# A change to a kernel

A Trainium2 kernel in raw Bass. Each change is traced through the code before it is run; then its result is given, and at the end why.

## The inputs

From the reference program:

~~~python
kernel_name = 'mk_conv_preact_d2_conv_nchw256_c097e9'
~~~

The reference program's inputs, by name, type and shape:

~~~text
x: float32 [4, 256, 64, 64]
L0_conv_cfc: float32 [256, 2]
L0_conv_theta_w: float32 [128, 256]
L0_conv_theta_b: float32 [128]
L0_conv_phi_w: float32 [128, 256]
L0_conv_phi_b: float32 [128]
L0_conv_g_w: float32 [128, 256]
L0_conv_g_b: float32 [128]
L0_conv_out_w: float32 [256, 128]
L0_conv_out_b: float32 [256]
L1_conv_w_qkv: float32 [768, 256]
L1_conv_w_out: float32 [256, 256]
L1_conv_b_out: float32 [256]
L1_conv_g: float32 [256]
~~~

## The kernel

This version passes the check below. Parts that the changes do not touch are left out, as marked.

~~~python
from contextlib import ExitStack
import concourse.bass as bass
from concourse import mybir
ALU = mybir.AluOpType
ACT = mybir.ActivationFunctionType
F32 = mybir.dt.float32
F32R = mybir.dt.float32r
AX = mybir.AxisListType
P = 128
N, C, L = 4, 256, 4096
KT = C // P
CH = C // 2
CK = 512
NCK = L // CK
QT = CK // P
NQ = 4
QW = L // NQ
JQ = QW // P
JT = L // P
GROUPS = 32
GC = C // GROUPS
# ... lines 22 to 27 left out
N_PAR = 13
def nonlocal_block(nc, x, par, wth, wph, wg, wout, x1):
    ctx = ExitStack()
    with ctx:
        def sb(name, shape, dt=F32):
            return ctx.enter_context(nc.sbuf_tensor(name, shape, dt))
        def sem(name):
            return ctx.enter_context(nc.semaphore(name))
        probs = sb("probs", [P, QT * NQ, QW])
        phi_h = sb("phi_h", [P, L], F32R)
        phi_l = sb("phi_l", [P, L], F32R)
        gT_h = sb("gT_h", [P, JT, P], F32R)
        gT_l = sb("gT_l", [P, JT, P], F32R)
        xs = sb("xs", [P, KT, L])
        pT_h = sb("pT_h", [P, 4, CK], F32R)
        pT_l = sb("pT_l", [P, 4, CK], F32R)
        th_h = sb("th_h", [P, CK], F32R)
        th_l = sb("th_l", [P, CK], F32R)
# ... lines 46 to 52 stand in the diff
        wph_h = sb("wph_h", [P, KT, CH], F32R)
# ... lines 54 to 60 stand in the diff
        grp = sb("grp", [P, P])
        tick = sb("tick", [P, 3])
        bst = sb("bst", [P, KT, NCK, 6])
        mv = sb("mv", [P, KT, 2])
        me = sb("me", [P, 2, KT])
        gs = sb("gs", [P, 2, KT])
        sm = sb("sm", [P, 12, KT])
        ab = sb("ab", [P, 3, KT])
        mx = sb("mx", [P, QT, NQ])
        nm = sb("nm", [P, QT])
        den = sb("den", [P, 2, QT, NQ])
        dsum = sb("dsum", [P, 2, QT])
        def of_phi(buf, i):
            return buf[:, i * KT * CK:(i + 1) * KT * CK].rearrange("p (k c) -> p k c", k=KT)
        def of_gT(buf, i):
            tiles = KT * QT
            return buf[:, i * tiles:(i + 1) * tiles, :].rearrange("p (k t) q -> p k (t q)", k=KT)
        def of_pT(buf, i):
            return buf[:, KT * i:KT * (i + 1), :]
        s_h = [of_phi(phi_h, 2), of_phi(phi_h, 3), of_phi(phi_l, 2), of_phi(phi_l, 3),
               of_phi(phi_h, 3), of_pT(pT_h, 0), of_pT(pT_h, 1), of_gT(gT_l, 3)]
        s_l = [of_gT(gT_h, 0), of_gT(gT_h, 1), of_gT(gT_l, 2), of_gT(gT_l, 3),
# ... lines 83 to 88 stand in the diff
        w_loaded = sem("w_loaded")
        x_piece = [sem(f"x_piece{i}") for i in range(PIECES)]
        x_loaded = sem("x_loaded")
        sq_loaded = sem("sq_loaded")
        res_loaded = sem("res_loaded")
        res_free = sem("res_free")
        consts = sem("consts")
        const_step = sem("const_step")
        gp_done = sem("gp_done")
        stats = sem("stats")
        step = sem("step")
        root = sem("root")
        ab_ready = sem("ab_ready")
        wh_ready = sem("wh_ready")
        wl_ready = sem("wl_ready")
        s_ready = sem("s_ready")
# ... lines 105 to 111 left out
        phih_ready = sem("phih_ready")
        g_turned = sem("g_turned")
        gTh_ready = sem("gTh_ready")
        gTl_ready = sem("gTl_ready")
        scored = sem("scored")
        a_used = sem("a_used")
        negmax = sem("negmax")
        exped = sem("exped")
        t_ready = sem("t_ready")
        t_used = sem("t_used")
        pTh_ready = sem("pTh_ready")
        th_mm = sem("th_mm")
        thh_ready = sem("thh_ready")
        thl_ready = sem("thl_ready")
        out_mm = sem("out_mm")
# ... lines 127 to 132 stand in the diff
        def a_idx(n, b, t, c):
            return n * A_IMG + NCK + b * A_BLOCK + t * NQ + c
        def a_tail(n, b):
            behind_scores = 0 if isinstance(b, int) and b == NCK - 1 else QT * NQ
            return n * A_IMG + NCK + (b + 1) * A_BLOCK + behind_scores
        def read(uses):
            return uses + 2
        T_STAGE = JT + 1
        T_IMG = NCK * T_STAGE
        T_INV = JT
        assert T_STAGE % 3 == 0
        def t_base(n, b):
            return n * T_IMG + b * T_STAGE
        def used(uses):
            return uses + 3
        def turned(c):
            return psO[:, :] if c % 2 == 0 else psT[:, 1, :]
        def out_tile(k, has_th):
            return psA[:, 1, k * CK:(k + 1) * CK] if has_th else psA[:, k, 0:CK]
        def cell(par, t, q):
            return probs[:, (t * NQ + q) if par == 0 else (q * NQ + t), :]
        x_v = x.rearrange("n (k p) l -> n p k l", p=P)
        x1_v = x1.rearrange("n (k p) l -> n p k l", p=P)
        block = ctx.enter_context(nc.Block())
        @block.sync
        def _(sp):
            for i in range(PIECES):
                cols = slice(i * (L // PIECES), (i + 1) * (L // PIECES))
                sp.dma_start(xs[:, :, cols], x_v[0, :, :, cols]).then_inc(x_piece[i], 16)
# ... lines 162 to 168 stand in the diff
                sp.dma_start(res[:], x_v[n, :, :, bass.ds(b * CK, CK)]).then_inc(res_loaded, 16)
                if has_th:
                    sp.wait_ge(th_mm, n * NCK + b + 2)
                    sp.dma_start(sq[:], x_v[n, :, :, bass.ds((b + 2) * CK, CK)]).then_inc(sq_loaded, 16)
                sp.wait_ge(a_used, read(a_tail(n, b) + 2))
                sp.dma_start(x1_v[n, :, :, bass.ds(b * CK, CK)], res[:]).then_inc(res_free, 16)
            def load_x(n):
                for k in range(KT):
                    sp.dma_start(xs[:, k, :], x_v[n, :, k, :]).then_inc(x_loaded, 16)
            def image(n, last):
                sp.dma_start(sq[:], x_v[n, :, :, 0:CK]).then_inc(sq_loaded, 16)
                sp.wait_ge(th_mm, n * NCK + 1)
                sp.dma_start(sq[:], x_v[n, :, :, CK:2 * CK]).then_inc(sq_loaded, 16)
                sp.wait_ge(phi_mm, (n + 1) * NCK)
                if last:
                    sp.sem_inc(x_loaded, 16 * KT)
                else:
                    load_x(n + 1)
                with sp.Fori(0, (NCK - 2) // 2) as pair:
                    for e in range(2):
                        stage(n, pair * 2 + e, True)
                stage(n, NCK - 2, False)
                stage(n, NCK - 1, False)
            with sp.Fori(0, N - 1) as n:
                image(n, False)
            image(N - 1, True)
            sp.wait_ge(res_free, 16 * (N * NCK + 1))
# ... lines 196 to 202 stand in the diff
            pool.memset(grp[:], 1.0 / GC).then_inc(const_step, 1)
            pool.wait_ge(const_step, 2)
            pool.affine_select(out=ident[:], in_=ident[:], compare_op=ALU.not_equal, fill=1.0, base=0,
                               pattern=[[-1, P]], channel_multiplier=1).then_inc(consts, 1)
            gv = grp[:].rearrange("p (a c) -> p a c", c=GC)
            pool.affine_select(out=gv, in_=gv, compare_op=ALU.is_ge, fill=0.0, base=0,
                               pattern=[[-GC, P // GC], [0, GC]], channel_multiplier=1).then_inc(const_step, 1)
            pool.wait_ge(const_step, 3)
            pool.affine_select(out=gv, in_=gv, compare_op=ALU.is_ge, fill=0.0, base=GC - 1,
                               pattern=[[GC, P // GC], [0, GC]], channel_multiplier=-1).then_inc(consts, 1)
            def carry(i):
                pool.tensor_tensor(tick[:, i:i + 1], ab[:, 0, 0:1], ab[:, 0, 0:1], ALU.add)
            def s_block(n, b):
                pool.wait_ge(sq_loaded, 16 * (n * NCK + b + 1))
                carry(0)
                for k in range(KT):
                    ins = pool.tensor_scalar(sq[:, k, :], sq[:, k, :], ab[:, 0, k:k + 1], ab[:, 1, k:k + 1],
                                             ALU.mult, ALU.add)
                ins.then_inc(sq_ready, 1)
            def s_chunk(n, c):
                cols = slice(c * CK, (c + 1) * CK)
                for k in range(KT):
# ... lines 225 to 230 stand in the diff
                for k in range(KT):
                    ins = pool.tensor_scalar(res[:, k, :], res[:, k, :], ab[:, 2, k:k + 1], ab[:, 1, k:k + 1],
                                             ALU.mult, ALU.add)
# ... lines 234 to 239 stand in the diff
                s_chunk(n, 0)
                s_chunk(n, 1)
            first_chunks(0)
            with pool.Fori(0, N) as n:
                for c in range(2, NCK):
                    s_chunk(n, c)
                    if c == 3:
                        s_block(n, 0)
                s_block(n, 1)
                with pool.Fori(0, (NCK - 2) // 2) as pair:
                    for e in range(2):
                        stage(n, pair * 2 + e, True)
                stage(n, NCK - 2, False)
                stage(n, NCK - 1, False)
                first_chunks(n + 1)
        @block.tensor
        def _(pe):
            pe.wait_ge(consts, 3)
            pe.wait_ge(w_loaded, 80)
            def three_pass(out, lh, ll, rh, rl, start, stop):
                pe.matmul(out, lh, rh, start=start, stop=False)
                pe.matmul(out, ll, rh, start=False, stop=False)
                return pe.matmul(out, lh, rl, start=False, stop=stop)
            def theta(n, b, out):
                pe.wait_ge(sq_ready, n * NCK + b + 1)
                for k in range(KT):
                    ins = pe.matmul(out, wth_s[:, k, :], sq[:, k, :], start=(k == 0), stop=(k == KT - 1))
                ins.then_inc(th_mm, 1)
            def scores(n, b, t, c):
                pe.wait_ge(a_used, read(a_idx(n, b, t, c) - 1))
                for h in range(2):
                    cols = slice(c * QW + h * CK, c * QW + (h + 1) * CK)
                    q = slice(t * P, (t + 1) * P)
                    ins = three_pass(psA[:, c % 2, h * CK:(h + 1) * CK], th_h[:, q], th_l[:, q],
                                     phi_h[:, cols], phi_l[:, cols], True, True)
                ins.then_inc(scored, 1)
            def turn(n, b, e, par, j):
                base = t_base(n, b)
                if j % JQ == 0:
                    pe.wait_ge(exped, (n * NCK + b + 1) * QT * NQ - NQ + j // JQ + 1)
                pe.wait_ge(t_used, used(base + j - 2))
                for t in range(QT):
                    ins = pe.transpose(psT[:, j % 3, t * P:(t + 1) * P],
                                       cell(par, t, j // JQ)[:, (j % JQ) * P:(j % JQ + 1) * P], ident[:])
                ins.then_inc(t_ready, 1)
            def weigh(n, b, j):
                pe.wait_ge(t_used, used(t_base(n, b) + j + 1))
                s = j % 4
                ins = three_pass(psO[:, :], gT_h[:, j, :], gT_l[:, j, :], pT_h[:, s, :], pT_l[:, s, :],
# ... lines 289 to 295 left out
            def stage(n, b, e, par, has_a, has_th):
                base = t_base(n, b)
                for j in range(1, JQ):
                    turn(n, b, e, par, j)
                    if j >= 2:
                        weigh(n, b, j - 2)
                for t in range(QT - 1):
                    for c in range(NQ):
                        if has_a:
                            scores(n, b + 1, t, c)
                        elif (t, c) == (1, 0):
                            group_means(n + 1)
                        for j in range(JQ * (t + 1) + 2 * c, JQ * (t + 1) + 2 * c + 2):
                            turn(n, b, e, par, j)
                            weigh(n, b, j - 2)
                pe.wait_ge(dg_ready, n * NCK + b + 1)
                pe.wait_ge(t_used, used(base + T_INV - 2))
                pe.matmul(psT[:, T_INV % 3, :], ones[:], dg_h[:].rearrange("p t q -> p (t q)"),
                          start=True, stop=False)
                pe.matmul(psT[:, T_INV % 3, :], ones[:], dg_l[:].rearrange("p t q -> p (t q)"),
                          start=False, stop=True).then_inc(t_ready, 1)
                if has_a:
                    scores(n, b + 1, QT - 1, 0)
                weigh(n, b, JT - 2)
                if has_a:
                    scores(n, b + 1, QT - 1, 1)
                    scores(n, b + 1, QT - 1, 2)
                weigh(n, b, JT - 1)
                if has_a:
                    scores(n, b + 1, QT - 1, 3)
                tail = a_tail(n, b)
# ... lines 327 to 341 stand in the diff
            pe.wait_ge(wh_ready, 1)
            pe.wait_ge(wl_ready, 1)
            with pe.Fori(0, N) as n:
                for c in range(NCK + 1):
                    if c == 3:
                        theta(n, 0, psT[:, 0, :])
                    if c < NCK:
                        pe.wait_ge(sh_ready, n * NCK + c + 1)
                        pe.wait_ge(sl_ready, n * NCK + c + 1)
                        pe.wait_ge(a_used, read(n * A_IMG + c - 1))
                        for w_h, w_l, half, done in ((wg_h, wg_l, 1, g_mm), (wph_h, wph_l, 0, phi_mm)):
                            for k in range(KT):
                                ins = three_pass(psA[:, c % 2, half * CK:(half + 1) * CK], w_h[:, k, :], w_l[:, k, :],
                                                 s_h[c][:, k, :], s_l[c][:, k, :], k == 0, k == KT - 1)
                            ins.then_inc(done, 1)
                    if c >= 1:
# ... lines 358 to 360 left out
                        for t in range(QT):
                            ins = pe.transpose(turned(c - 1)[:, t * P:(t + 1) * P],
                                               probs[:, (c - 1) % 2, t * P:(t + 1) * P], ident[:])
# ... lines 364 to 372 left out
                with pe.Fori(0, (NCK - 2) // 2) as pair:
                    for e in range(2):
                        stage(n, pair * 2 + e, 0, e, True, True)
                stage(n, NCK - 2, 0, 0, True, False)
                stage(n, NCK - 1, 1, 1, False, False)
        @block.scalar
        def _(act):
# ... lines 380 to 389 left out
            def s_high(n, c):
                act.wait_ge(s_ready, n * NCK + c + 1)
                act.activation(s_h[c], xs[:, :, c * CK:(c + 1) * CK], ACT.Copy).then_inc(sh_ready, 1)
            def theta_h(n, b, src):
                act.wait_ge(th_mm, n * NCK + b + 1)
                act.activation(th_h[:], src, ACT.Identity,
                               bias=pr[:, C_THB:C_THB + 1]).then_inc(thh_ready, 1)
            def prob_h(n, b, e, j):
                act.wait_ge(t_ready, t_base(n, b) + j + 1)
                act.activation(pT_h[:, j % 4, :], psT[:, j % 3, :], ACT.Copy).then_inc(pTh_ready, 1)
            def stage(n, b, e, par, has_a, has_th):
                for j in range(JQ):
                    prob_h(n, b, e, j)
                    if j % 2 == 0 and j > 0:
                        exp(n, b, par, QT - 1, j // 2)
                for t in range(QT - 1):
                    for c in range(NQ):
                        if has_a and t >= 1:
                            exp(n, b + 1, 1 - par, t - 1, c)
                        for j in range(JQ * (t + 1) + 2 * c, JQ * (t + 1) + 2 * c + 2):
                            prob_h(n, b, e, j)
                        if not has_a and t == 1 and c >= 1:
                            gate_root(n + 1, c - 1)
# ... lines 413 to 422 stand in the diff
            act.wait_ge(w_loaded, 80)
# ... lines 424 to 430 stand in the diff
            s_high(0, 1)
            with act.Fori(0, N) as n:
                for c in range(NCK + 1):
                    if c == 3:
                        theta_h(n, 0, psT[:, 0, :])
                    if c + 2 < NCK:
                        s_high(n, c + 2)
                    if c < NCK:
                        act.wait_ge(g_mm, n * NCK + c + 1)
                        act.activation(probs[:, c % 2, 0:CK], psA[:, c % 2, CK:2 * CK], ACT.Identity,
                                       bias=pr[:, C_GB:C_GB + 1]).then_inc(g_copied, 1)
                        act.wait_ge(phi_mm, n * NCK + c + 1)
                        act.activation(phi_h[:, c * CK:(c + 1) * CK], psA[:, c % 2, 0:CK], ACT.Identity,
                                       bias=pr[:, C_PHB:C_PHB + 1]).then_inc(phih_ready, 1)
                    if c >= 1:
                        act.wait_ge(g_turned, n * NCK + c)
                        act.activation(gT_h[:, (c - 1) * QT:c * QT, :],
                                       turned(c - 1).rearrange("p (t q) -> p t q", t=QT), ACT.Copy).then_inc(gTh_ready, 1)
# ... lines 449 to 453 left out
                with act.Fori(0, (NCK - 2) // 2) as pair:
                    for e in range(2):
                        stage(n, pair * 2 + e, 0, e, True, True)
                stage(n, NCK - 2, 0, 0, True, False)
                stage(n, NCK - 1, 1, 1, False, False)
        @block.vector
        def _(dve):
            tt, ts_ = dve.tensor_tensor, dve.tensor_scalar
# ... lines 462 to 468 left out
            def gate(n, part):
                first = (0, 3, R1, R2, R3)[part]
                count = [first]
# ... lines 472 to 475 left out
                if part == 0:
# ... lines 477 to 482 left out
                    link(tt(sm[:, 0, :], mean, mean, ALU.mult))
                    link(tt(me[:, 1, :], sm[:, 0, :], var, ALU.add))
                elif part == 1:
                    dve.wait_ge(gp_done, n + 1)
                    link(dve.tensor_copy(gs[:].rearrange("p a k -> p (a k)"), psA[:, 0, 0:2 * KT]))
                    link(tt(sm[:, 1, :], gs[:, 0, :], gs[:, 0, :], ALU.mult))
                    link(tt(sm[:, 2, :], gs[:, 1, :], sm[:, 1, :], ALU.subtract))
                    link(ts_(sm[:, 3, :], sm[:, 2, :], EPS_GN, None, ALU.add))
                    assert count[0] == R1
                elif part == 2:
                    dve.wait_ge(root, 3 * n + 1)
                    link(dve.reciprocal(sm[:, 5, :], sm[:, 4, :]))
                    link(tt(sm[:, 0, :], var, sm[:, 5, :], ALU.mult))
                    link(tt(sm[:, 6, :], sm[:, 0, :], sm[:, 5, :], ALU.mult))
                    link(ts_(sm[:, 7, :], sm[:, 6, :], L / (L - 1.0), EPS_STD, ALU.mult, ALU.add))
                    assert count[0] == R2
                elif part == 3:
                    link(tt(sm[:, 0, :], mean, gs[:, 0, :], ALU.subtract))
                    link(tt(sm[:, 1, :], sm[:, 0, :], sm[:, 5, :], ALU.mult))
                    link(tt(sm[:, 2, :], sm[:, 1, :], pr[:, C_CFC0:C_CFC0 + KT], ALU.mult))
                    dve.wait_ge(root, 3 * n + 2)
                    link(tt(sm[:, 6, :], sm[:, 8, :], pr[:, C_CFC1:C_CFC1 + KT], ALU.mult))
                    link(tt(sm[:, 9, :], sm[:, 2, :], sm[:, 6, :], ALU.add))
                    assert count[0] == R3
                else:
# ... lines 508 to 510 left out
                    link(tt(ab[:, 0, :], sm[:, 0, :], sm[:, 5, :], ALU.mult))
                    link(ts_(ab[:, 2, :], ab[:, 0, :], 1.0, None, ALU.add))
                    dve.scalar_tensor_tensor(out=ab[:, 1, :], in0=gs[:, 0, :], scalar=-1.0, in1=ab[:, 0, :],
                                             op0=ALU.mult, op1=ALU.mult).then_inc(ab_ready, 1)
                    assert count[0] == STEPS
            def s_low(n, c):
                dve.wait_ge(sh_ready, n * NCK + c + 1)
                tt(s_l[c], xs[:, :, c * CK:(c + 1) * CK], s_h[c].bitcast(F32),
                   ALU.subtract).then_inc(sl_ready, 1)
            def evac(n, b, par, t, c):
                dve.wait_ge(scored, (n * NCK + b) * QT * NQ + t * NQ + c + 1)
                dve.tensor_scalar(cell(par, t, c), psA[:, c % 2, :], 1.0, None, ALU.mult, ALU.max,
# ... lines 523 to 526 left out
            def low(out, ps, bias, high):
                if bias is None:
                    return dve.tensor_tensor(out, ps, high.bitcast(F32), ALU.subtract)
                return dve.scalar_tensor_tensor(out=out, in0=ps, scalar=bias, in1=high.bitcast(F32),
                                                op0=ALU.add, op1=ALU.subtract)
            def theta_l(n, b, src, done, count):
                dve.wait_ge(thh_ready, n * NCK + b + 1)
                low(th_l[:], src, pr[:, C_THB:C_THB + 1], th_h[:]).then_inc(done, count)
            def prob_l(n, b, e, j):
                dve.wait_ge(pTh_ready, (n * NCK + b) * JT + j + 1)
                low(pT_l[:, j % 4, :], psT[:, j % 3, :], None, pT_h[:, j % 4, :]).then_inc(t_used, 1)
            def inverse_sums(n, b, par):
# ... lines 539 to 543 left out
                for t in range(QT):
                    ins = dve.tensor_scalar(dg_h[:, t, :], ident[:], dsum[:, 1, t:t + 1], None, ALU.mult)
                ins.then_inc(sums, 1)
                dve.wait_ge(sums, (n * NCK + b) * 3 + 3)
                for t in range(QT):
                    ins = dve.scalar_tensor_tensor(out=dg_l[:, t, :], in0=ident[:], scalar=dsum[:, 1, t:t + 1],
                                                   in1=dg_h[:, t, :].bitcast(F32), op0=ALU.mult, op1=ALU.subtract)
                ins.then_inc(dg_ready, 1)
            def stage(n, b, e, par, has_a, has_th):
                for j in range(1, JQ):
                    prob_l(n, b, e, j)
                for t in range(QT - 1):
                    for c in range(NQ):
                        if has_a:
# ... lines 558 to 562 left out
                        if has_a and (t, c) == (1, 1):
                            dve.wait_ge(x_loaded, 16 * KT * (n + 1))
                            channel_stats(b, 0)
                        if has_a and (t, c) == (1, 3):
                            channel_stats(b, 1).then_inc(stats, 1)
                        if not has_a:
# ... lines 569 to 571 left out
                            elif (t, c) == (1, 1):
                                gate(n + 1, 1)
                            elif (t, c) == (1, 2):
                                gate(n + 1, 2)
                            elif (t, c) == (1, 3):
                                gate(n + 1, 3)
                            elif (t, c) == (2, 0):
                                dve.wait_ge(res_ready, n * NCK + b + 1)
                                gate(n + 1, 4)
                            elif t == 2 and c >= 2:
                                s_low(n + 1, c - 2)
                    if has_a:
                        neg_max(n, b + 1, t)
                if has_a:
                    for c in range(NQ - 1):
# ... lines 587 to 593 stand in the diff
                dve.wait_ge(res_ready, n * NCK + b + 1)
                for k in range(KT):
                    if has_th and k == 1:
                        theta_l(n, b + 2, psA[:, 0, 0:CK], a_used, 1)
                    if has_a and k == 1:
                        prob_l(n, b + 1, 1 - e, 0)
                    dve.wait_ge(out_mm, (n * NCK + b) * KT + k + 1)
                    ins = dve.scalar_tensor_tensor(out=res[:, k, :], in0=out_tile(k, has_th),
                                                   scalar=pr[:, C_OUTB + k:C_OUTB + k + 1], in1=res[:, k, :],
                                                   op0=ALU.add, op1=ALU.add)
                    if k == 1 or not has_th:
                        ins.then_inc(a_used, 1)
            dve.wait_ge(consts, 3)
            for c in range(NCK):
                if c % (NCK // PIECES) == 0:
                    dve.wait_ge(x_piece[c // (NCK // PIECES)], 16)
                chunk_stats(c)
            dve.wait_ge(w_loaded, 80)
# ... lines 612 to 617 stand in the diff
            s_low(0, 1)
            with dve.Fori(0, N) as n:
                for c in range(NCK + 1):
                    if c == 3:
                        theta_l(n, 0, psT[:, 0, :], thl_ready, 1)
                    if c + 2 < NCK:
                        s_low(n, c + 2)
                    if c < NCK:
                        dve.wait_ge(phih_ready, n * NCK + c + 1)
                        low(phi_l[:, c * CK:(c + 1) * CK], psA[:, c % 2, 0:CK], pr[:, C_PHB:C_PHB + 1],
                            phi_h[:, c * CK:(c + 1) * CK]).then_inc(a_used, 1)
                    if c >= 1:
                        dve.wait_ge(gTh_ready, n * NCK + c)
                        js = slice((c - 1) * QT, c * QT)
                        low(gT_l[:, js, :], turned(c - 1).rearrange("p (t q) -> p t q", t=QT), None,
# ... lines 633 to 639 left out
                with dve.Fori(0, (NCK - 2) // 2) as pair:
                    for e in range(2):
                        stage(n, pair * 2 + e, 0, e, True, True)
                stage(n, NCK - 2, 0, 0, True, False)
                stage(n, NCK - 1, 1, 1, False, False)
R1, R2, R3, STEPS = 7, 11, 16, 20
def linear_attention_block(nc, x1, par, wqkv, wout, y):
    ctx = ExitStack()
    with ctx:
        def sb(name, shape, dt=F32):
            return ctx.enter_context(nc.sbuf_tensor("l1_" + name, shape, dt))
        def sem(name):
            return ctx.enter_context(nc.semaphore("l1_" + name))
        xb = sb("xb", [P, 2, KT, L])
        kraw = sb("kraw", [P, KT, L])
        vT = sb("vT", [P, JT, C])
# ... lines 656 to 659 left out
        wh = sb("wh", [P, KT, 3 * C], F32R)
        wl = sb("wl", [P, KT, 3 * C], F32R)
        wo = sb("wo", [P, KT, C])
        kT = sb("kT", [P, KT, CK])
        qs = sb("qs", [P, 2, 2, C])
# ... lines 665 to 671 left out
        pr = sb("pr", [P, N_PAR])
# ... lines 673 to 683 left out
        wf = kraw[:, :, 0:3 * C]
        ke = tf
        mT = kraw[:, 0, 0:2 * C].rearrange("p (g o) -> p g o", g=KT)
        cT = kraw[:, 0, 4 * C:5 * C].rearrange("p (g o) -> p g o", g=KT)
# ... lines 688 to 699 left out
        consts = sem("consts")
# ... lines 701 to 748 left out
        def _(sp):
            for i in range(PIECES):
                cols = slice(i * (L // PIECES), (i + 1) * (L // PIECES))
                sp.dma_start(xb[:, 0, :, cols], x1_v[0, :, :, cols]).then_inc(x_piece[i], 16)
            for dst, src in ((wf, wqkv.rearrange("(k p) o -> p k o", p=P)),
                             (wo[:], wout.rearrange("(k p) o -> p k o", p=P)), (pr[:], par[:, :])):
# ... lines 755 to 768 left out
        def _(pool):
            pool.memset(ident[:], 0.0).then_inc(const_step, 1)
            pool.memset(grp[:], 1.0 / GC).then_inc(const_step, 1)
            pool.memset(omean[:], 1.0 / C).then_inc(consts, 1)
            pool.memset(epsc[:], EPS_LN).then_inc(consts, 1)
            pool.memset(cm[:], 0.0).then_inc(consts, 1)
# ... lines 775 to 777 left out
            pool.affine_select(out=ident[:], in_=ident[:], compare_op=ALU.not_equal, fill=1.0, base=0,
                               pattern=[[-1, P]], channel_multiplier=1).then_inc(consts, 1)
            gv = grp[:].rearrange("p (a c) -> p a c", c=GC)
            pool.affine_select(out=gv, in_=gv, compare_op=ALU.is_ge, fill=0.0, base=0,
                               pattern=[[-GC, P // GC], [0, GC]], channel_multiplier=1).then_inc(const_step, 1)
            pool.wait_ge(const_step, 3)
            pool.affine_select(out=gv, in_=gv, compare_op=ALU.is_ge, fill=0.0, base=GC - 1,
                               pattern=[[GC, P // GC], [0, GC]], channel_multiplier=-1).then_inc(consts, 1)
            def t_low(n, c, buf):
                pool.wait_ge(th_ready, n * NCK + c + 1)
                pool.tensor_tensor(t_l[:, buf, :, :], tf[:], t_h[:, buf, :, :].bitcast(F32),
                                   ALU.subtract).then_inc(tl_ready, 1)
            def q_norm(n, c, h):
                pool.wait_ge(q_inv, n * NP + c * 2 + h + 1)
                v = qs[:, h, :, :].rearrange("p t (a d) -> p (t a) d", d=DH)
                pool.tensor_tensor(v, v, rq[:, h, 2, :].unsqueeze(2).to_broadcast([P, 2 * HEADS, DH]),
                                   ALU.mult).then_inc(q_normed, 1)
# ... lines 795 to 816 left out
        def _(pe):
# ... lines 818 to 821 left out
            pe.wait_ge(consts, 5)
            group_means(0)
            pe.wait_ge(w_loaded, 48)
            for k in range(KT):
                ins = pe.matmul(ps[:, 0, 0:1], omean[:], pr[:, C_BOUT + k:C_BOUT + k + 1],
# ... lines 827 to 830 left out
            def qv(n, c, buf, h, first):
                if first:
# ... lines 833 to 835 left out
                for t in range(2):
                    at = slice((2 * h + t) * P, (2 * h + t + 1) * P)
                    for k in range(KT):
                        for i, (a, b) in enumerate(((t_h, wh), (t_l, wh), (t_h, wl))):
                            ins = pe.matmul(ps[:, 2 * h + t, :], a[:, buf, k, at], b[:, k, 0:2 * C],
                                            start=(k == 0 and i == 0), stop=(k == KT - 1 and i == 2))
                ins.then_inc(qv_mm, 1)
            def k_proj(n, c, buf, o, first):
                if first:
# ... lines 845 to 847 left out
                w = slice((4 + o) * P, (5 + o) * P)
# ... lines 849 to 853 left out
            def q_turn(n, c, h, first):
                pe.wait_ge(q_normed, n * NP + c * 2 + h + 1)
                if not first:
# ... lines 857 to 866 left out
            def chunk_qkv(n, c, buf, first, second=False):
                if not first:
                    pe.wait_ge(tl_ready, n * NCK + c + 1)
                    pe.wait_ge(th_ready, n * NCK + c + 1)
                    qv(n, c, buf, 0, first)
                k_proj(n, c, buf, 0, first)
                if not first:
                    q_turn(n, c - 1, 1, second)
                qv(n, c, buf, 1, first)
                k_proj(n, c, buf, 1, first)
                q_turn(n, c, 0, first)
            def k_turn(n, c, o, first):
                pe.wait_ge(k_exped, n * NS + c * KT + o + 1)
                if not first:
# ... lines 881 to 892 left out
            def y_prod(n, c, par, first):
                if not first:
# ... lines 895 to 904 left out
            with pe.Fori(0, N) as n:
# ... lines 906 to 931 left out
                for g in range(KT):
                    ins = pe.matmul(ps[:, 1, g * C:(g + 1) * C], cT[:, g, :], wo[:, g, :], start=True, stop=True)
# ... lines 934 to 946 left out
        def _(act):
            act.wait_ge(w_loaded, 48)
            for k in range(KT):
                act.activation(wh[:, k, 0:C], wf[:, k, 0:C], ACT.Copy)
                act.activation(wh[:, k, C:2 * C], wf[:, k, 2 * C:3 * C], ACT.Copy)
                act.activation(wh[:, k, 2 * C:3 * C], wf[:, k, C:2 * C], ACT.Copy).then_inc(wh_ready, 1)
            act.wait_ge(consts, 5)
            def t_high(n, c, buf):
                act.wait_ge(t_normed, n * NCK + c + 1)
                act.activation(t_h[:, buf, :, :], tf[:], ACT.Copy).then_inc(th_ready, 1)
# ... lines 957 to 959 left out
            def v_copy(n, c, h):
                act.activation(vT[:, bass.ds(c * QT + 2 * h, 2), :], ps[:, 2 * h:2 * h + 2, C:2 * C],
                               ACT.Copy).then_inc(v_copied, 1)
            def q_copy(n, c, h):
                act.wait_ge(q_turned, n * NP + c * 2 + h + 1)
                act.activation(q[:, :, bass.ds(c * CK + h * 2 * P, 2 * P)],
                               ps[:, 6 + h, :].rearrange("p (o t) -> p o t", o=KT), ACT.Copy).then_inc(q_copied, 1)
            def chunk_qkv(n, c, buf, first, more):
                if more and not first:
# ... lines 969 to 971 left out
                if not first:
# ... lines 973 to 980 left out
            def k_exp(n, c, o, first):
                if first:
# ... lines 983 to 992 left out
            def y_copy(n, c, par, first):
                if not first:
# ... lines 995 to 1038 left out
        def _(dve):
            def heads(ap):
                return ap.rearrange("p t (a d) -> p t a d", d=DH)
            def t_norm(n, c, half, first=False):
                if not first:
                    dve.wait_ge(tl_ready, n * NCK + c)
                for k in range(KT):
                    ins = dve.tensor_scalar(tf[:, k, :], xb[:, half, k, chunk(c)], ab[:, 0, k:k + 1],
                                            ab[:, 1, k:k + 1], ALU.mult, ALU.add)
                ins.then_inc(t_normed, 1)
            def q_shift(n, c, h):
                i = n * NP + c * 2 + h
                dve.wait_ge(qv_mm, i + 1)
                src = heads(ps[:, 2 * h:2 * h + 2, 0:C])
                dve.tensor_reduce(rq[:, h, 0, :], src, AX.X, ALU.max).then_inc(q_maxed, 1)
                dve.wait_ge(q_maxed, i + 1)
                dve.tensor_tensor(heads(qs[:, h, :, :]), src,
                                  rq[:, h, 0, :].rearrange("p (t a) -> p t a", t=2).unsqueeze(3)
                                  .to_broadcast([P, 2, HEADS, DH]), ALU.subtract).then_inc(q_shifted, 1)
            def q_sum(n, c, h):
                i = n * NP + c * 2 + h
                dve.wait_ge(q_exped, i + 1)
                dve.tensor_reduce(rq[:, h, 1, :], heads(qs[:, h, :, :]), AX.X, ALU.add).then_inc(q_summed, 1)
                dve.wait_ge(q_summed, i + 1)
                dve.reciprocal(rq[:, h, 2, :], rq[:, h, 1, :]).then_inc(q_inv, 1)
            def k_copy(n, c, o):
                dve.wait_ge(k_mm, n * NS + c * KT + o + 1)
                dve.tensor_scalar(kraw[:, o, chunk(c)], ps[:, 4 + o, :], 1.0, None, ALU.mult, ALU.max,
# ... lines 1067 to 1071 left out
            def kT_copy(n, c, o, first):
                if not first:
# ... lines 1074 to 1076 left out
            def z_and_y(n, c, par, half):
                dve.wait_ge(rstd_ready, n * NCK + c + 1)
                for o in range(KT):
                    ins = tt(yb[:, par, o, :], yb[:, par, o, :], rstd[:, par, :], ALU.mult)
                ins.then_inc(z_ready, 1)
                dve.wait_ge(z_ready, n * NCK + c + 1)
                for o in range(KT):
                    at = xb[:, half, o, chunk(c)]
                    ins = dve.scalar_tensor_tensor(out=at, in0=yb[:, par, o, :], scalar=pr[:, C_LNG + o:C_LNG + o + 1],
                                                   in1=at, op0=ALU.mult, op1=ALU.add)
                ins.then_inc(y_ready, 1)
            tt = dve.tensor_tensor
            mean, var = mv[:, :, 0], mv[:, :, 1]
            class Steps:
                def __init__(self, sem, first, done=0):
                    self.sem, self.first, self.done = sem, first, done
                def __call__(self, ins):
                    self.done += 1
                    ins.then_inc(self.sem, 1)
                    dve.wait_ge(self.sem, self.first + self.done)
            def channel_means(n):
# ... lines 1098 to 1104 left out
                link(tt(sm[:, 0, :], mean, mean, ALU.mult))
                link(tt(me[:, 1, :], sm[:, 0, :], var, ALU.add))
            def norm_columns(n):
# ... lines 1108 to 1110 left out
                link(tt(sm[:, 1, :], gs[:, 0, :], gs[:, 0, :], ALU.mult))
                link(tt(sm[:, 2, :], gs[:, 1, :], sm[:, 1, :], ALU.subtract))
# ... lines 1113 to 1116 left out
                link(dve.scalar_tensor_tensor(out=ab[:, 1, :], in0=gs[:, 0, :], scalar=-1.0, in1=ab[:, 0, :],
                                              op0=ALU.mult, op1=ALU.mult))
# ... lines 1119 to 1132 left out
            dve.wait_ge(consts, 5)
# ... lines 1134 to 1136 left out
            dve.tensor_scalar(bc[:], pr[:, C_BOUT:C_BOUT + KT], bsum[:], None,
                              ALU.subtract).then_inc(bc_ready, 1)
            for k in range(KT):
                dve.wait_ge(wh_ready, k + 1)
                for dst, src in ((0, 0), (C, 2 * C), (2 * C, C)):
                    ins = dve.tensor_tensor(wl[:, k, dst:dst + C], wf[:, k, src:src + C],
                                            wh[:, k, dst:dst + C].bitcast(F32), ALU.subtract)
                ins.then_inc(wl_ready, 1)
            dve.tensor_reduce(wsum[:, 0, :], wo[:], AX.X, ALU.add).then_inc(wo_step, 1)
            dve.wait_ge(wo_step, 1)
            dve.tensor_scalar(wsum[:, 1, :], wsum[:, 0, :], -1.0 / C, None, ALU.mult).then_inc(wo_step, 1)
            dve.wait_ge(wo_step, 2)
            for k in range(KT):
                ins = dve.tensor_scalar(wo[:, k, :], wo[:, k, :], wsum[:, 1, k:k + 1], None, ALU.add)
            ins.then_inc(wo_step, 1)
            t_norm(0, 1, 0)
            q_shift(0, 0, 0)
            with dve.Fori(0, N // 2) as two:
              for half in range(2):
# ... lines 1156 to 1167 stand in the diff
                    chunk_qk(c)
                chunk_qk(NCK - 1, last=True)
                dve.wait_ge(x_loaded[1 - half], two * 16 * KT + 16 * KT)
                for o in range(KT):
                    kT_copy(n, 0, o, True)
                chunk_stats(0, 1 - half)
                with dve.Fori(1, NCK) as c:
                    for o in range(KT):
                        kT_copy(n, c, o, False)
                    chunk_stats(c, 1 - half)
                mlink = Steps(m_step, n * M_STEPS)
                dve.wait_ge(k_exped, (n + 1) * NS)
                mlink(dve.tensor_reduce(kcol[:, 1, :], kst[:, :, 1, :], AX.X, ALU.add))
                mlink(dve.reciprocal(kcol[:, 2, :], kcol[:, 1, :]))
                dve.wait_ge(ctx_mm, (n + 1) * NS)
                for g in range(KT):
                    for a in range(P // DH):
                        r = slice(a * DH, (a + 1) * DH)
                        ins = dve.tensor_scalar(cm[r, g, r], ps[r, 6 + g, r], DH ** -0.5 / L, None, ALU.mult)
                mlink(ins)
                dve.wait_ge(m_mm, 2 * n + 1)
                mlink(dve.tensor_copy(kraw[:, 0, 4 * C:5 * C], ps[:, 0, 0:KT * P]))
                channel_means(n + 1)
                dve.wait_ge(m_mm, 2 * n + 2)
                for g in range(KT):
                    ins = dve.tensor_scalar(mT[:, g, :], ps[:, 1, g * C:(g + 1) * C], kcol[:, 2, g:g + 1], None,
                                            ALU.mult)
# ... lines 1195 to 1205 left out
def program(nc, x, par, wth, wph, wg, wout, wqkv, wo, y):
    x1 = nc.dram_tensor("x1_between", [N, C, L], F32, kind="Internal").ap()
    nonlocal_block(nc, x, par, wth, wph, wg, wout, x1)
    linear_attention_block(nc, x1, par, wqkv, wo, y)
def kernel(**inputs):
# ... lines 1211 to 1216 left out
    par = np.concatenate([columns(a) for a in (
        i["L0_conv_cfc"][:, 0], i["L0_conv_cfc"][:, 1], i["L0_conv_theta_b"], i["L0_conv_phi_b"], i["L0_conv_g_b"],
        i["L0_conv_out_b"], i["L1_conv_b_out"], i["L1_conv_g"])], axis=1)
    arrays = {"x": i["x"].reshape(N, C, L), "par": par, "wth": i["L0_conv_theta_w"].T, "wph": i["L0_conv_phi_w"].T,
              "wg": i["L0_conv_g_w"].T, "wout": i["L0_conv_out_w"].T, "wqkv": i["L1_conv_w_qkv"].T,
# ... lines 1222 to 1227 left out
    args.append(nc.dram_tensor("out_y", [N, C, L], F32, kind="ExternalOutput").ap())
    program(nc, *args)
    r = run_bass_kernel_spmd(nc, [fed], core_ids=[0])
    return r.results[0]["out_y"].reshape(N, C, 64, 64)
~~~

## The check

Each version is built for the chip and then run in the instruction-level simulator with its race detector on. The run must end, and the outputs must be finite and agree with the reference within bounds. A version can fail by a data race, a semaphore race, a deadlock, NaN or inf, wrong values, a read of memory that it has not written, or a refusal by the build. The simulator fills memory that was never written with NaN and refuses most reads of bytes that still belong to an earlier tile.

## Change 1, to the kernel above

~~~diff
--- before.py
+++ after.py
@@ -46,7 +46,8 @@
         sq = sb("sq", [P, KT, CK])
         res = sb("res", [P, KT, CK])
         o_n = sb("o_n", [P, CK])
-        rb = sb("rb", [P, CK])
+        o_h = sb("o_h", [P, CK], F32R)
+        o_l = sb("o_l", [P, CK], F32R)
         dg_h = sb("dg_h", [P, QT, P], F32R)
         dg_l = sb("dg_l", [P, QT, P], F32R)
         wth_s = sb("wth_s", [P, KT, CH])
@@ -54,7 +55,8 @@
         wph_l = sb("wph_l", [P, KT, CH], F32R)
         wg_h = sb("wg_h", [P, KT, CH], F32R)
         wg_l = sb("wg_l", [P, KT, CH], F32R)
-        wout_s = sb("wout_s", [P, C])
+        wout_h = sb("wout_h", [P, C], F32R)
+        wout_l = sb("wout_l", [P, C], F32R)
         pr = sb("pr", [P, N_PAR])
         ident = sb("ident", [P, P])
         ones = sb("ones", [P, P], F32R)
@@ -83,6 +85,7 @@
                of_gT(gT_h, 3), of_pT(pT_l, 0), of_pT(pT_l, 1), of_gT(gT_h, 3)]
         wph_s, wg_s = (probs[:, 12, i * KT * CH:(i + 1) * KT * CH].rearrange("p (k c) -> p k c", k=KT)
                        for i in range(2))
+        wout_s = probs[:, 13, 0:C]
         psA = ctx.enter_context(nc.psum_tensor("psA", [P, 2, 2 * CK], F32))
         psT = ctx.enter_context(nc.psum_tensor("psT", [P, 3, CK], F32))
         psO = ctx.enter_context(nc.psum_tensor("psO", [P, CK], F32))
@@ -127,6 +130,8 @@
         sums = sem("sums")
         dg_ready = sem("dg_ready")
         rb_ready = sem("rb_ready")
+        oh_ready = sem("oh_ready")
+        ol_ready = sem("ol_ready")
         pv_done = sem("pv_done")
         A_BLOCK = QT * NQ + 2
         A_IMG = NCK + NCK * A_BLOCK + 2
@@ -162,7 +167,7 @@
             for dst, src in ((wth_s[:], wth.rearrange("(k p) o -> p k o", p=P)),
                              (wph_s, wph.rearrange("(k p) o -> p k o", p=P)),
                              (wg_s, wg.rearrange("(k p) o -> p k o", p=P)),
-                             (wout_s[:], wout[:, :]), (pr[:], par[:, :])):
+                             (wout_s, wout[:, :]), (pr[:], par[:, :])):
                 sp.dma_start(dst, src).then_inc(w_loaded, 16)
             def stage(n, b, has_th):
                 sp.wait_ge(res_free, 16 * (n * NCK + b + 1))
@@ -196,7 +201,7 @@
         @block.gpsimd
         def _(pool):
             pool.memset(ident[:], 0.0).then_inc(const_step, 1)
-            pool.memset(rb[:, 0:P], 1.0).then_inc(consts, 1)
+            pool.memset(o_n[:, 0:P], 1.0).then_inc(consts, 1)
             pool.memset(tick[:, 0:1], 0.0).then_inc(res_free, 16)
             pool.memset(tick[:, 1:2], 0.0).then_inc(t_used, 3)
             pool.memset(tick[:, 2:3], 0.0).then_inc(a_used, 2)
@@ -225,6 +230,9 @@
                     ins = pool.tensor_scalar(xs[:, k, cols], xs[:, k, cols], ab[:, 0, k:k + 1], ab[:, 1, k:k + 1],
                                              ALU.mult, ALU.add)
                 ins.then_inc(s_ready, 1)
+            def out_low(n, b):
+                pool.wait_ge(oh_ready, n * NCK + b + 1)
+                pool.tensor_tensor(o_l[:], o_n[:], o_h[:].bitcast(F32), ALU.subtract).then_inc(ol_ready, 1)
             def stage(n, b, has_th):
                 pool.wait_ge(res_loaded, 16 * (n * NCK + b + 1))
                 carry(2)
@@ -234,6 +242,7 @@
                 ins.then_inc(res_ready, 1)
                 if has_th:
                     s_block(n, b + 2)
+                out_low(n, b)
             def first_chunks(n):
                 pool.wait_ge(ab_ready, n + 1)
                 carry(1)
@@ -327,15 +336,16 @@
                 if has_th:
                     pe.wait_ge(a_used, read(tail - 1))
                     theta(n, b + 2, psA[:, 0, 0:CK])
-                pe.wait_ge(t_used, used(base + T_INV + 1))
+                pe.wait_ge(ol_ready, n * NCK + b + 1)
                 for k in range(KT):
                     if has_th:
                         if k == 0:
                             pe.wait_ge(a_used, read(tail))
                     else:
                         pe.wait_ge(a_used, read(tail - 1 + k))
-                    pe.matmul(out_tile(k, has_th), wout_s[:, k * P:(k + 1) * P], o_n[:],
-                              start=True, stop=True).then_inc(out_mm, 1)
+                    w = slice(k * P, (k + 1) * P)
+                    three_pass(out_tile(k, has_th), wout_h[:, w], wout_l[:, w], o_h[:], o_l[:],
+                               True, True).then_inc(out_mm, 1)
                     if has_a and k == (0 if has_th else 1):
                         turn(n, b + 1, 1 - e, 1 - par, 0)
             group_means(0)
@@ -413,10 +423,13 @@
                         if not has_a and t == 2 and c >= 2:
                             s_high(n + 1, c - 2)
                 act.wait_ge(t_ready, t_base(n, b) + T_INV + 1)
-                act.activation(rb[:], psT[:, T_INV % 3, :], ACT.Copy).then_inc(rb_ready, 1)
+                act.activation(o_n[:], psT[:, T_INV % 3, :], ACT.Copy).then_inc(rb_ready, 1)
                 if has_a:
                     for c in range(NQ):
                         exp(n, b + 1, 1 - par, QT - 2, c)
+                act.wait_ge(t_used, used(t_base(n, b) + T_INV + 1))
+                act.activation(o_h[:], o_n[:], ACT.Copy).then_inc(oh_ready, 1)
+                if has_a:
                     exp(n, b + 1, 1 - par, QT - 1, 0)
                 if has_th:
                     theta_h(n, b + 2, psA[:, 0, 0:CK])
@@ -424,7 +437,8 @@
             for i in range(3):
                 gate_root(0, i)
             act.wait_ge(consts, 3)
-            act.activation(ones[:], rb[:, 0:P], ACT.Copy)
+            act.activation(ones[:], o_n[:, 0:P], ACT.Copy)
+            act.activation(wout_h[:], wout_s, ACT.Copy)
             act.activation(wph_h[:], wph_s, ACT.Copy)
             act.activation(wg_h[:], wg_s, ACT.Copy).then_inc(wh_ready, 1)
             s_high(0, 0)
@@ -587,7 +601,7 @@
                         evac(n, b + 1, 1 - par, QT - 1, c)
                 dve.wait_ge(pv_done, n * NCK + b + 1)
                 dve.wait_ge(rb_ready, n * NCK + b + 1)
-                dve.tensor_tensor(o_n[:], psO[:], rb[:], ALU.mult).then_inc(t_used, 1)
+                dve.tensor_tensor(o_n[:], psO[:], o_n[:], ALU.mult).then_inc(t_used, 1)
                 if has_a:
                     evac(n, b + 1, 1 - par, QT - 1, NQ - 1)
                     neg_max(n, b + 1, QT - 1)
@@ -612,6 +626,7 @@
             for part in range(5):
                 gate(0, part)
             dve.wait_ge(wh_ready, 1)
+            tt(wout_l[:], wout_s, wout_h[:].bitcast(F32), ALU.subtract)
             tt(wph_l[:], wph_s, wph_h[:].bitcast(F32), ALU.subtract)
             tt(wg_l[:], wg_s, wg_h[:].bitcast(F32), ALU.subtract).then_inc(wl_ready, 1)
             s_low(0, 0)
@@ -1156,12 +1171,15 @@
                 n = two * 2 + half
                 def chunk_qk(c, first=False, last=False):
                     for h in range(2):
-                        if not (first and h == 0):
+                        if first and h == 0:
+                            q_sum(n, c, 0)
+                        else:
                             q_shift(n, c, h)
                         k_copy(n, c, h)
                         if last:
                             k_max(n, h)
-                        q_sum(n, c, h)
+                        if not (first and h == 0):
+                            q_sum(n, c, h)
                 chunk_qk(0, first=True)
                 with dve.Fori(1, NCK - 1) as c:
                     t_norm(n, c + 1, half)
~~~

### Trace

1. The diff, hunk by hunk.
   - `rb` [P,512] goes; `o_h`, `o_l` [P,512] F32R come.
   - `wout_s` [P,256] becomes `wout_h`, `wout_l` F32R.
   - `wout_s` becomes a view, `probs[:, 13, 0:C]`.
   - New semaphores: `oh_ready`, `ol_ready`.
   - The weight DMA targets the view.
   - The Pool memset of ones moves from `rb` to `o_n`.
   - Pool gains `out_low`, called at the end of every Pool `stage`.
   - PE waits on `ol_ready` instead of `t_used`; the output product takes three passes.
   - ACT copies the inverse sums into `o_n`, later waits on `t_used` and writes `o_h`.
   - The setup on ACT and DVE splits `wout`; DVE multiplies `o_n` in place.
   - In the second block, the first `q_sum` moves ahead of `k_copy`.

2. Space in the first block, bytes per partition.
   - `probs` 65536; four phi/gT buffers 65536; `xs` 32768; `pT` pair 16384; `th` pair 4096; `sq`, `res` 8192. Sum 192512.
   - `o_n`, `o_h`, `o_l` 6144; `dg` pair 4096; `wth_s` 1024; four wph/wg splits 4096; `wout` pair 2048. Sum 209920.
   - `pr` 52; `ident`, `ones`, `grp` 1536; the small tiles 12+384+48+96+24+64+16+128+32 = 804. Sum 212312.
   - The Trainium skill's SBUF page gives 224 KiB less 16 KiB of scratch, about 208 KiB = 212992. The margin is about 500 bytes, and rounding every small tile up to 64 bytes adds about 360. It fits.

3. Is slot 13 of `probs` overwritten before `wout_s` is split? The setup puts wph and wg in slot 12, and the chunk phase uses `probs[:, c % 2, ...]`, slots 0 and 1. Slot 13 is next written by `evac`, which waits on `scored`. PE reaches `scores` only after `pe.wait_ge(wl_ready, 1)`, and that increment sits on the DVE subtraction of `wg_l`, behind the `wout_l` one. The five DMAs give 80, which ACT awaits by `act.wait_ge(w_loaded, 80)`. The view holds its data long enough.

4. `ones` reads `o_n[:, 0:P]` behind `act.wait_ge(consts, 3)`; the memset contributes one of those three increments. The bytes are written under the new name before the read.

5. Can ACT overwrite `o_n` in stage b while Pool still reads it for stage b-1? ACT waits for `t_ready` of the inverse matmul of stage b. PE issues that matmul after its `ol_ready` wait of stage b-1, and `ol_ready` is raised by Pool's completed subtraction. The chain ACT ← PE ← Pool orders the write. `o_h` and `o_l` are rewritten only after DVE's `pv_done` wait for stage b, behind PE's output matmuls of b-1, so their reuse is ordered too.

6. The removed PE wait, `used(base + T_INV + 1)` = base+36, now stands on ACT. The 36 is 3 from the memset, 32 from `prob_l` and 1 from the `o_n` multiply, the last being DVE's 33rd increment of the stage. PE inherits it through `oh_ready` and `ol_ready`. `turn(n, b + 1, ..., 0)` keeps its own wait, base+34, which covers the reader of `psT` slot 0 at j=30.

7. Legality: `out_low` has only SBUF operands, as Pool needs, given that it cannot reach PSUM. DVE's `o_n` multiply has one PSUM input. The three output passes into one tile start with `start=True`, the rest accumulate. No refusal appears here.

8. Waiting order in a middle stage, n=0, b=2, `has_th` true.
   - Pool: `res_loaded` 48, `res_ready`, `s_block(0, 4)`, then `out_low` waits for `oh_ready` 3.
   - PE: scores, `theta(0, 4)`, then waits for `ol_ready` 3. Theta needs `sq_ready` 5, which Pool raises before `out_low`.
   - DVE: three evacs, `pv_done` 3, `rb_ready` 3, multiply.
   - ACT: inverse copy, four exps of row QT-2, `t_used`, `o_h`.

   No engine needs something that its partner issues behind the blocked wait. The middle stage runs.

9. The last stage of image 0: n=0, b=7, `has_a` and `has_th` false. Question: does anything ACT needs before its tail come from Pool after `out_low`?
   - Pool runs `stage(n, NCK - 1, False)` and then `first_chunks(n + 1)`. With the new last line of `stage`, the order is `res_ready`, `out_low(0, 7)`, then `first_chunks(1)`.
   - `out_low(0, 7)` begins with `pool.wait_ge(oh_ready, n * NCK + b + 1)`, that is 8. Stages 0 to 6 supply 7 increments. The eighth is ACT's `o_h` activation in the tail of stage 7.
   - ACT's `stage` first runs t = 0, 1, 2. At t=2, c=2 the lines are `if not has_a and t == 2 and c >= 2:` / `s_high(n + 1, c - 2)`, hence `s_high(1, 0)`.
   - `s_high(1, 0)` waits with `act.wait_ge(s_ready, n * NCK + c + 1)` for 8+0+1 = 9.

10. The count of `s_ready`: `s_chunk` increments it once. `first_chunks(0)` gives 2 and the loop over c = 2..7 gives 6, so 8 by the end of image 0's chunk phase. The ninth comes only from `s_chunk(1, 0)` inside `first_chunks(1)`, behind `out_low(0, 7)` on the Pool queue.

11. The cycle: Pool waits for `oh_ready` 8; ACT would raise it only after passing `s_ready` 9; Pool would raise that only after passing `oh_ready` 8. The Trainium skill's PSUM page calls the ScalarE and GpSimd queues strict FIFO, so neither engine can bring its later instruction forward. DVE's `s_low(1, 0)` stops on `sh_ready` 9, and PE then runs out of `t_used`. Before the change Pool's stage ended at `res_ready` (and `s_block`), with no dependence on ACT's tail, so `first_chunks(1)` could run during the t loop.

12. Does an unseen line break the cycle? `first_chunks` starts with `pool.wait_ge(ab_ready, n + 1)`, and the printed Fori body fixes its place after the last stage. No lines of the first block's Pool section are omitted. ACT's `s_high` stands in printed code too. Nothing hidden reorders them.

13. The second block: the first `q_sum(n, 0, 0)` moves ahead of `k_copy`, its wait on `q_exped` included. The ACT and PE lines that would show that order are mostly left out, so no verdict is drawn there; execution does not reach it.

14. Weighing: buffer reuse, space and operand rules close. The cycle of step 11 forms on every schedule at the end of image 0, before any second-block instruction. The expected result is a hang in stage 7 of the first image, with Pool and ACT waiting on each other.

Verdict before the run: it deadlocks (chance of passing: 3 in 100).

### Result

The version deadlocked.

~~~text
DeadlockException: Deadlock detected!
simulate(): machine quiescent with 14 timeline(s) still parked — deadlock:
  Core 0: ACT waits for PL, PL waits for ACT.
  The program has branches, so an instruction said to be still to come may never run.
  Core 0: ACT is stuck at I-3685 (Activation, kernel.py:402): s_ready (Sem118) is 8 and must be >= 9. PL I-321 (TensorScalarPtr, kernel.py:230) adds 1 on each pass of its loop, and PL is stuck in that loop at I-428; 7 more instructions would add to it.
  Core 0: PL is stuck at I-428 (TensorTensor, kernel.py:235): oh_ready (Sem144) is 7 and must be >= 8. ACT I-3182 (Activation, kernel.py:431) adds 1 on each pass of its loop, and ACT is stuck in that loop at I-3685; 3 more instructions would add to it.
  Core 0: SP is stuck at I-208 (DMACopy, kernel.py:179): a_used (Sem131) is 154 and
~~~

## Trying a fix

Steps 9 to 11 found this cycle: ACT's `s_ready` 8 against 9, PL's `oh_ready` 7 against 8. Stage 7 needs `first_chunks(n + 1)` issued before `out_low`; moving that Pool call leaves ACT's and DVE's early splits where they stand.

~~~diff
--- before.py
+++ after.py
@@ -243,5 +243,6 @@
                 if has_th:
                     s_block(n, b + 2)
-                out_low(n, b)
+                if has_th or b < NCK - 1:
+                    out_low(n, b)
             def first_chunks(n):
                 pool.wait_ge(ab_ready, n + 1)
@@ -262,4 +263,5 @@
                 stage(n, NCK - 1, False)
                 first_chunks(n + 1)
+                out_low(n, NCK - 1)
         @block.tensor
         def _(pe):
~~~

`first_chunks(n + 1)` needs only `ab_ready`, which DVE raises after `res_ready`, so `s_ready` reaches 10 before Pool waits on `oh_ready`. ACT then passes both `s_high` calls and reaches `o_h`. Each image still gets eight `out_low` calls in order, and no space is added. The remaining risk is the early `q_sum` in the second block, whose ACT and PE partners are mostly left out; it likely holds. Chance of passing: 85 in 100.

The patched version passed the check.

The run bears out the cure: the version passes, and with it the early `q_sum`, which no run tested alone; the patched version was not run on a chip. Nothing of the change is taken back. Pool's last `out_low` now follows two `s_chunk` calls, but ACT's `o_h` already stood behind both `s_high` calls, which need those two chunks, so `out_low` could not have started before them in any case. Moving ACT's early `s_high` calls behind `o_h`, and DVE's `s_low` behind its multiply, would be another place to break the cycle; that was not run.

## Why change 1 failed

The deciding rule is queue order: an engine's wait holds back everything behind it, as the Trainium skill's PSUM page has it ("ScalarE/VectorE/GpSimdE queues are strict FIFO"); the wait counts come from the code. Before the change Pool's last stage held no wait on ACT's tail, so the next image's first chunks stood next on its queue, held only by `ab_ready`, which does not depend on that tail. A chip would hang too (not run): these are the kernel's own semaphores, and each missing increment stands behind the other engine's wait.

The trace in hindsight. The trace's forecast was right, by the real cause; steps 9 to 11 decided it. The space sum stands at 212312 bytes, the `t_used` target at base+36, and `consts` at three increments.

Step 13 left the moved `q_sum` open because of left-out lines. The patched version keeps that edit unaltered and passes, so in the simulator it causes no failure there. The same holds for the reuse of `o_n` and for `wout_s` in `probs` slot 13. Step 2's margin is settled as well: the version was built and ran.

To carry over. When a change adds a wait on another engine, trace every kind of stage, the last one with its interleaved next-image work included: check that the awaited increment, and everything before it on its engine's queue, needs nothing, directly or through a third engine, that the waiting engine issues after that wait.
